# A change to a kernel

A Trainium2 kernel in raw Bass. Each change is traced through the code before it is run; then its result is given, and at the end why.

## The inputs

From the reference program:

~~~python
kernel_name = 'mk_adaln_ffn_d1_seqx_r8_f404a4'
~~~

The reference program's inputs, by name, type and shape:

~~~text
x: float32 [128, 32, 512]
cond_128: float32 [128, 128]
fside_S_0: float32 [32]
L0_cond_weight: float32 [32, 8, 9]
L0_cond_c_weight: float32 [32, 128]
L0_ffn_w_gate: float32 [1376, 512]
L0_ffn_w_up: float32 [1376, 512]
L0_ffn_w_down: float32 [512, 1376]
~~~

## The kernel

This version passes the check below. Parts that the changes do not touch are left out, as marked.

~~~python
from contextlib import ExitStack
import concourse.bass as bass
from concourse import mybir
ALU = mybir.AluOpType
ACT = mybir.ActivationFunctionType
F32 = mybir.dt.float32
BF16 = mybir.dt.bfloat16
I16 = mybir.dt.int16
AX_X = mybir.AxisListType.X
P = 128
QMAX = 127.0
SMALLEST_SCALE = 1e-8
MAGIC = 12582912.0
LOW = 0x4200
PAD = 4
STEP = 8
FIRST = 2
SECOND = 5
QUARTER_STEP = 4
def adaln_ffn(nc, x, x_first, x_slabs, x_quads, cond_ctx_bias, taps, quad_taps, w_gate_up, w_down, out):
    N, C, L = x.shape
    CI = P // (2 * STEP)
    GROUPS = C // CI
    INTER = w_down.shape[1]
    assert N == P and CI == 8 and L == 512
    KT = L // P
    JT = -(-INTER // P)
    TAIL = INTER - (JT - 1) * P
    assert w_gate_up.shape == (JT * P, 2, L)
    SPAN = 512 // CI
    SPANS = L // SPAN
    SLOTS = GROUPS * SPANS
    PAIRS = SPANS // 2
    BLOCKS = (SPAN + 2 * PAD) // STEP
    REACH = STEP + 2 * PAD
    BAND = CI * REACH
    NEW = SPAN // STEP
    SLAB_BLOCKS = PAIRS * NEW + 1
    SLAB = SLAB_BLOCKS * N
    HALVES = (slice(0, P // 2), slice(P // 2, P))
    assert BLOCKS == NEW + 1
    QUADS = SPANS // 4
    QUAD_BLOCKS = (SPAN + 2 * PAD) // QUARTER_STEP
    QUAD_REACH = QUARTER_STEP + 2 * PAD
    QUAD_BAND = CI * QUAD_REACH
    QUARTERS = tuple(slice(P // 4 * r, P // 4 * (r + 1)) for r in range(4))
    QUAD_PIECES = ((0, QUAD_BLOCKS // 2), (QUAD_BLOCKS // 2, QUAD_BLOCKS))
    LAST_GROUP = GROUPS - 1
    assert x_slabs.shape == (GROUPS - 1, P, SLAB) and x_first.shape == (P, BAND + FIRST * N)
    assert x_quads.shape == (P, QUADS * QUAD_BLOCKS * N)
    assert taps.shape == (P, (GROUPS - 2) * BAND) and quad_taps.shape == (P, QUAD_BAND)
    TPG = CI * P
    TILES = C
    PIECES = ((0, 512), (512, 512), (1024, INTER - 1024))
    NP = len(PIECES)
    LAST_PARTS = ((0, 256), (256, 416), (416, L))
    H_BUFS, SG_BUFS, HQ_BUFS, HQT_BUFS, XO_BUFS, YQ_BUFS, WDQ_BUFS = 3, 2, 2, 6, 4, 4, 2
    LAG = 4
    LATE = 8
    W_SLOTS = 10
    LAST_BY_DVE = 864
    LAST = TILES - 1
    ENDING = TILES - 2
    assert ENDING == 30
    FRONT = 8
    IN_FOURS = 2 * SPANS + 4
    with ExitStack() as ctx:
        def sb(name, shape, dt=F32):
            return ctx.enter_context(nc.sbuf_tensor(name, shape, dt))
        def sem(name):
            return ctx.enter_context(nc.semaphore(name))
        xq_mem = sb("xq_mem", [P, C * KT * N], BF16)
        wgu_t = sb("wgu_t", [P, 2, KT, INTER], BF16)
        wd_t = sb("wd_t", [P, JT, L], BF16)
        wd_scale_row = sb("wd_scale_row", [P, L])
        gu_scale_row = sb("gu_scale_row", [P, 2, INTER])
        sg_mem = sb("sg_mem", [P, SG_BUFS * INTER])
        slab0_taps0 = sb("slab0_taps0", [P, BAND + SLAB])
        slab1 = sb("slab1", [P, QUADS * QUAD_BLOCKS * N])
        y_mem = sb("y_mem", [P, CI * L])
        h_mem = sb("h_mem", [P, H_BUFS * INTER])
        hq_mem = sb("hq_mem", [P, (HQ_BUFS + HQT_BUFS) * (JT * P // 2) + 2 * L])
        yq_mem = sb("yq_mem", [P, YQ_BUFS * L], BF16)
        xo_mem = sb("xo_mem", [P, XO_BUFS * L])
        band_rest = sb("band_rest", [P, (GROUPS - 2) * BAND])
        quad_band = sb("quad_band", [P, QUAD_BAND])
        ident = sb("ident", [P, P])
# ... lines 88 to 98 left out
        d_inv = sb("d_inv", [P, KT])
        y_part = sb("y_part", [P, 2, CI, SPANS // 2])
        y_max = sb("y_max", [P, 2, CI + 1])
        x_scale_mem = sb("x_scale", [P, GROUPS, 3, 4])
# ... lines 103 to 112 left out
        def pair_blocks(k):
            g, i = divmod(k, PAIRS)
            return slabs[g % 2][:, NEW * i:NEW * i + BLOCKS, :]
        def new_words(k):
            i = k % PAIRS
            return slice(N * (NEW * i + (1 if i else 0)), N * (NEW * i + BLOCKS))
        def x_scale_of(i):
            g, c = divmod(i, CI)
            return x_scale_mem[:, g, c // 3, c % 3:c % 3 + 1]
        def band(g):
            words = band_rest[:, BAND * (g - 1):BAND * g] if g else slab0_taps0[:, 0:BAND]
            return words.rearrange("p (c o) -> p c o", c=CI)
        xq_t = xq_mem[:, :].rearrange("p (g k t) -> p g k t", g=GROUPS, k=KT)
        y_early = xq_mem[:, 2 * CI * KT * N:].bitcast(F32)
        y = [(y_early if g == 1 else y_mem[:, :]).rearrange("p (c l) -> p c l", c=CI) for g in range(GROUPS)]
        yq = yq_mem[:, :].rearrange("p (c l) -> p c l", c=YQ_BUFS)
        W_WORDS = 2 * L
        W_LOW = 6
        assert W_LOW * W_WORDS <= hq_mem.shape[1] and (W_SLOTS - W_LOW) * W_WORDS <= h_mem.shape[1]
        w_in = [(hq_mem[:, W_WORDS * s:W_WORDS * (s + 1)] if s < W_LOW else
                 h_mem[:, W_WORDS * (s - W_LOW):W_WORDS * (s - W_LOW + 1)]).rearrange("p (m l) -> p m l", m=2)
                for s in range(W_SLOTS)]
        def low_half(words):
            return words.bitcast(BF16).rearrange("p (l h) -> p h l", h=2)[:, 0, :]
        W_LAST = hq_mem.shape[1] - INTER
        assert W_LAST >= W_WORDS * 5
        wd_in = [slab0[:, INTER * i:INTER * (i + 1)] for i in range(KT - 1)] + [hq_mem[:, W_LAST:]]
        HQ_WORDS = JT * P // 2
# ... lines 141 to 145 left out
        hq_t = [hq_mem[:, b * HQ_WORDS:(b + 1) * HQ_WORDS].bitcast(BF16).rearrange("p (j n) -> p j n", n=P)
                for b in range(HQ_BUFS, HQ_BUFS + HQT_BUFS)]
        last_out = sg[(TILES - 2) % SG_BUFS][:, 0:L]
        down_out = hq_mem[:, (HQ_BUFS + HQT_BUFS) * HQ_WORDS:].rearrange("p (b l) -> p b l", b=2)
        xo = xo_mem[:, :].rearrange("p (c l) -> p c l", c=XO_BUFS)
        assert LATE * L <= SLAB and LATE % XO_BUFS == 0
        xo_late = slab0[:, 0:LATE * L].rearrange("p (c l) -> p c l", c=LATE)
        def xo_of(i):
            return xo[:, i % XO_BUFS, :] if i < TILES - LATE else xo_late[:, i - (TILES - LATE), :]
        banks = [ctx.enter_context(nc.psum_tensor(f"bank{i}", [P, 512], F32)) for i in range(8)]
# ... lines 156 to 158 left out
        def conv_bank(q):
            return banks[(6, 7, 4, 5)[q % 4] if q < FRONT or q >= IN_FOURS else (6, 7)[q % 2]]
        def conv_before(q):
            return q - 2 if FRONT + 2 <= q < IN_FOURS + 2 else q - 4
        BY_ACT = [2, 4, 5] + list(range(8, 18)) + list(range(19, 32, 2))
        BY_DVE = [q for q in range(SLOTS) if q not in BY_ACT]
        def halves(bank):
            return bank[:, :].bitcast(BF16)
        small_in = sem("small_in")
        first_in = sem("first_in")
# ... lines 169 to 189 left out
        xq_turned = sem("xq_turned")
        xq_copied = sem("xq_copied")
        gu_max_ready = sem("gu_max_ready")
        gu_scale_ready = sem("gu_scale_ready")
# ... lines 194 to 203 left out
        wd_row_turned = sem("wd_row_turned")
        wd_row_copied = sem("wd_row_copied")
        pad_zero = sem("pad_zero")
        gate_done = sem("gate_done")
# ... lines 208 to 223 left out
        down_scaled = sem("down_scaled")
        out_ready = sem("out_ready")
        residual_in = [sem(f"residual_in{t}") for t in range(XO_BUFS)]
        late_residuals_in = sem("late_residuals_in")
        late_stored = sem("late_stored")
        last_down_done = sem("last_down_done")
        last_down_scaled = sem("last_down_scaled")
        stored = [sem(f"stored{t}") for t in range(XO_BUFS)]
        ROW_PARTS = ((0, 4), (4, 8), (8, JT))
        XQ_USES = [("scales", 0, 0), ("scales", 0, 1), ("tokens", 0, 0), ("scales", 1, 0), ("scales", 1, 1),
                   ("scales", 2, 0), ("scales", 2, 1)]
        XQ_BANKS = [gate_bank[0], gate_bank[1], gate_bank[0], gate_bank[1], up_bank[1], down_bank[1], down_bank[0]]
        W_LATE = 6
        BY_PE = 2
        def use(kind, part, m):
            return XQ_USES.index((kind, part, m))
        def xq_bank_of(n):
            return XQ_BANKS[n]
        def w_bank_of(j):
            return w_bank[j % 2] if j < W_LATE else down_bank[j % 2]
        LOOP = 7
        PAIRS_AT = {7: 9}
        FOURS_AT = {9: 2 * PAIRS + 2, 17: 3 * PAIRS, 19: 3 * PAIRS + 2}
        CHANNELS_AT = {7: [10, 11], 8: [12, 13], 9: [14, 15]}
        CHANNELS_AT.update({first + i: [c + 2 * i, c + 2 * i + 1]
                            for first, c in ((13, 2 * CI), (22, 3 * CI)) for i in range(CI // 2)})
        LOADS_AT = {7: 10, 8: 11, 11: 12, 13: 13, 15: 14, 17: 15}
        def spans_at(i, by):
            first = 2 * FOURS_AT.get(i, PAIRS_AT.get(i, 0))
            n = 4 if i in FOURS_AT else 2 if i in PAIRS_AT else 0
            return [q for q in range(first, first + n) if q in by]
        def down_bank_of(i):
            return banks[6 + i % 2] if TILES - 3 <= i < TILES - 1 else down_bank[i % 2]
        def conv_bank_free(engine, q):
            if q in BY_ACT:
                engine.wait_ge(conv_copied, BY_ACT.index(q) + 1)
            else:
                engine.wait_ge(y_ready, BY_DVE.index(q) + 1)
        def y_free(engine, g):
            engine.wait_ge(yq_ready, CI * (1 if g == 2 else 3) - BY_PE)
            engine.wait_ge(xq_turned, use("tokens", 0, 0) + 1)
        def rows(j):
            return P if j < JT - 1 else TAIL
        block = ctx.enter_context(nc.Block())
        @block.sync
        def _(sp):
            def load_first():
                sp.dma_start(slab0_taps0[:, 0:BAND + FIRST * N], x_first).then_inc(first_in, 16)
            def load_third():
                words = slice(SECOND * N, BLOCKS * N)
                sp.dma_start(slab0[:, words], x_slabs[0, :, words]).then_inc(pair_in[0], 16)
            def load_pair(k):
                g, i = divmod(k, PAIRS)
                if i == 0 and g == 2:
                    sp.wait_ge(wdq_ready, KT - 1)
                words = new_words(k)
                sp.dma_start(slab_words[g % 2][:, words], x_slabs[g, :, words]).then_inc(pair_in[k], 16)
            def load_quad_piece(k):
                j, i = divmod(k - LAST_GROUP * PAIRS, 2)
                if j == 0 and i == 0:
                    sp.wait_ge(conv_done, 2 * SPANS)
                words = slice(N * (QUAD_BLOCKS * j + QUAD_PIECES[i][0]), N * (QUAD_BLOCKS * j + QUAD_PIECES[i][1]))
                sp.dma_start(slab1[:, words], x_quads[:, words]).then_inc(pair_in[k], 16)
            def load_taps_of_group_1():
                sp.dma_start(band_rest[:, 0:BAND], taps[:, 0:BAND]).then_inc(taps_1_in, 16)
            def load_other_taps():
                sp.dma_start(band_rest[:, BAND:], taps[:, BAND:]).then_inc(taps_rest_in, 16)
                sp.dma_start(quad_band[:, :], quad_taps).then_inc(quad_taps_in, 16)
            def load_w(j):
                if j >= W_SLOTS:
                    sp.wait_ge(w_turned, j - W_SLOTS + 1)
                sp.dma_start(w_in[j % W_SLOTS], w_gate_up[P * j:P * (j + 1), :, :])\
                    .then_inc(w_tile_in[j % W_SLOTS], 16)
            def load_w_down(o):
                if o == KT - 1:
                    sp.wait_ge(w_turned, 6)
                else:
                    sp.wait_ge(conv_done, SPANS)
                sp.dma_start(wd_in[o], w_down[P * o:P * (o + 1), :]).then_inc(wd_tile_in[o], 16)
            def turn_w_down(o):
                sp.wait_ge(wdq_ready, o + 1)
                sp.dma_start_transpose(wd_t[:, :, P * o:P * (o + 1)], wdq[o % WDQ_BUFS])\
                    .then_inc(wd_turned[o % WDQ_BUFS], 16)
            def turn_yq(n):
                g, c = divmod(n, CI)
                sp.wait_ge(yq_ready, n - BY_PE + 1)
                sp.dma_start_transpose(xq_t[:, g, :, P * c:P * (c + 1)], yq[:, n % YQ_BUFS, :])\
                    .then_inc(yq_turned[n % YQ_BUFS], 16)
            def load_residual(i):
                if i < XO_BUFS:
                    for b in range(WDQ_BUFS):
                        sp.wait_ge(wd_turned[b], 16 * KT // WDQ_BUFS)
                sp.dma_start(xo[:, i % XO_BUFS, :], x[:, i, :]).then_inc(residual_in[i % XO_BUFS], 16)
            def turn_hq(i):
                sp.wait_ge(hq_ready, i + 1)
                if i == 0:
                    sp.wait_ge(pad_zero, WDQ_BUFS + HQ_BUFS)
                if i == TILES - 1:
                    sp.wait_ge(last_hq_ready, 1)
                if i >= HQT_BUFS:
                    sp.wait_ge(down_done, i - HQT_BUFS + 1)
                sp.dma_start_transpose(hq_t[i % HQT_BUFS], hq[i % HQ_BUFS]).then_inc(hq_turned[i % HQT_BUFS], 16)
            def load_late_residuals():
                sp.wait_ge(conv_done, 3 * SPANS)
                sp.dma_start(xo_late, x[:, TILES - LATE:TILES, :]).then_inc(late_residuals_in, 16)
            def store(i):
                sp.wait_ge(out_ready, i + 1)
                sp.dma_start(out[:, i, :], xo_of(i))\
                    .then_inc(stored[i % XO_BUFS] if i < TILES - LATE else late_stored, 16)
            def store_end_of_last():
                cols = slice(*LAST_PARTS[2])
                sp.wait_ge(last_ready[2], 1)
                sp.dma_start(out[:, TILES - 1, cols], xo_of(TILES - 1)[:, cols]).then_inc(late_stored, 16)
            def next_residual(i):
                if XO_BUFS <= i < TILES - LATE:
                    sp.wait_ge(stored[i % XO_BUFS], 16 * (i // XO_BUFS))
                    load_residual(i)
            load_first()
            load_third()
            load_pair(1)
            load_pair(2)
            load_w(0)
            load_pair(3)
            load_w(1)
            load_taps_of_group_1()
            load_pair(4)
            load_w(2)
            load_w(3)
            load_w(4)
            load_pair(5)
            load_w(5)
            load_w(6)
            load_pair(6)
            load_w(7)
            load_w(8)
            load_w(9)
            load_w(10)
            load_pair(7)
            load_w_down(0)
            load_w_down(1)
            load_w_down(2)
            load_w_down(3)
            load_other_taps()
            turn_yq(2)
            turn_yq(3)
            turn_yq(4)
            turn_w_down(0)
            turn_yq(5)
            turn_yq(6)
            turn_w_down(1)
            turn_w_down(2)
            load_pair(8)
            turn_hq(0)
            turn_w_down(3)
            turn_yq(7)
            turn_hq(1)
            load_pair(9)
            turn_hq(2)
            turn_hq(3)
            load_residual(2)
            load_residual(3)
            load_residual(0)
            turn_hq(4)
            load_residual(1)
            turn_yq(8)
            store(0)
            turn_hq(5)
            next_residual(4)
            turn_yq(9)
            store(1)
            for i in range(LOOP, ENDING + 1):
                if i in LOADS_AT:
                    if LOADS_AT[i] < LAST_GROUP * PAIRS:
                        load_pair(LOADS_AT[i])
                    else:
                        load_quad_piece(LOADS_AT[i])
                if i == 15:
                    load_late_residuals()
                for n in CHANNELS_AT.get(i - 1, []):
                    turn_yq(n)
                store(i - LAG - 1)
# ... lines 405 to 414 left out
            for b in range(XO_BUFS):
                sp.wait_ge(stored[b], 16 * ((TILES - LATE) // XO_BUFS))
            sp.wait_ge(late_stored, 16 * (LATE + len(LAST_PARTS) - 1))
        @block.gpsimd
        def _(pool):
# ... lines 420 to 425 left out
            def round_w(j):
                r = rows(j)
                pool.wait_ge(gu_inv_ready, j + 1)
                for m in range(2):
                    wj = w_in[j % W_SLOTS][0:r, m, :]
                    last = pool.tensor_scalar(wj, wj, gu_inv[0:r, j, m:m + 1], MAGIC + LOW, ALU.mult, ALU.add)
                last.then_inc(w_rounded, 1)
            def convert_down(o):
                pool.wait_ge(d_rounded, o + 1)
                if o >= WDQ_BUFS:
                    pool.wait_ge(wd_turned[o % WDQ_BUFS], 16 * (o // WDQ_BUFS))
                pool.tensor_scalar(wdq[o % WDQ_BUFS][:, 0:INTER], wd_in[o], -MAGIC, 1.0, ALU.add, ALU.mult)\
                    .then_inc(wdq_ready, 1)
            def convert_y(n):
                g, c = divmod(n, CI)
                pool.wait_ge(y_rounded, n + 1)
                if n >= BY_PE + YQ_BUFS:
                    pool.wait_ge(yq_turned[n % YQ_BUFS], 16 * ((n - BY_PE) // YQ_BUFS))
                pool.tensor_scalar(yq[:, n % YQ_BUFS, :], y[g][:, c, :], -MAGIC, 1.0, ALU.add, ALU.mult)\
                    .then_inc(yq_ready, 1)
            for b in range(WDQ_BUFS):
                pool.memset(wdq[b][:, INTER:JT * P], 0.0).then_inc(pad_zero, 1)
            def shift_span(q):
                g, i = divmod(q, SPANS)
                span = y[g][:, :, SPAN * i:SPAN * (i + 1)]
                pool.wait_ge(shift_ready, 1)
                pool.wait_ge(conv_copied, BY_ACT.index(q) + 1)
                pool.tensor_tensor(span, span, shift[:, CI * g:CI * (g + 1)].unsqueeze(2).broadcast_to([P, CI, SPAN]),
                                   ALU.add).then_inc(y_shifted, 1)
            def scale_silu(i, p):
                at, n = PIECES[p]
                s = sg[i % SG_BUFS][:, at:at + n]
                if i == 0:
                    pool.wait_ge(xq_copied, use("scales", p, 1) + 1)
                pool.wait_ge(silu_done, NP * i + p + 1)
                pool.tensor_tensor(s, s, gu_scale_row[:, 1, at:at + n], ALU.mult).then_inc(silu_scaled, 1)
            def add_residual(i):
                if i < TILES - LATE:
                    pool.wait_ge(residual_in[i % XO_BUFS], 16 * (i // XO_BUFS + 1))
                else:
                    pool.wait_ge(late_residuals_in, 16)
                pool.wait_ge(down_scaled, i + 1)
                pool.tensor_tensor(xo_of(i), xo_of(i), down_out[:, i % 2, :], ALU.add).then_inc(out_ready, 1)
            def add_middle_of_last():
                cols = slice(*LAST_PARTS[1])
                pool.wait_ge(last_down_scaled, 2)
                pool.tensor_tensor(xo_of(LAST)[:, cols], xo_of(LAST)[:, cols], last_out[:, cols], ALU.add)\
                    .then_inc(last_ready[1], 1)
            def clear_pads():
                pool.wait_ge(w_turned, JT)
                for b in range(HQ_BUFS):
                    pool.memset(hq[b][:, INTER:JT * P], 0.0).then_inc(pad_zero, 1)
            shift_span(2)
            shift_span(4)
            shift_span(5)
            round_w(0)
            round_w(1)
            shift_span(8)
            shift_span(9)
            round_w(2)
            round_w(3)
            round_w(4)
            round_w(5)
            shift_span(10)
            round_w(6)
            round_w(7)
# ... lines 492 to 496 left out
            convert_y(4)
            shift_span(11)
            clear_pads()
            scale_silu(0, 0)
# ... lines 501 to 508 left out
            scale_silu(2, 1)
            convert_y(6)
            convert_down(1)
            scale_silu(2, 2)
            convert_down(2)
            scale_silu(3, 0)
            scale_silu(3, 1)
            scale_silu(3, 2)
            convert_down(3)
            scale_silu(4, 0)
            scale_silu(4, 1)
            convert_y(7)
            scale_silu(4, 2)
            scale_silu(5, 0)
            scale_silu(5, 1)
            shift_span(12)
            shift_span(13)
            shift_span(14)
            shift_span(15)
            shift_span(16)
            shift_span(17)
            scale_silu(5, 2)
            scale_silu(6, 0)
            scale_silu(6, 1)
            scale_silu(6, 2)
            add_residual(0)
            add_residual(1)
            convert_y(8)
            convert_y(9)
            for i in range(LOOP, ENDING):
                scale_silu(i, 0)
                add_residual(i - LAG - 1)
                scale_silu(i, 1)
                for q in spans_at(i, BY_ACT):
                    shift_span(q)
                scale_silu(i, 2)
                for n in CHANNELS_AT.get(i, []):
                    convert_y(n)
            add_residual(25)
            scale_silu(30, 0)
            scale_silu(30, 1)
            scale_silu(30, 2)
            scale_silu(31, 0)
# ... lines 552 to 560 left out
        def _(act):
# ... lines 562 to 564 left out
            act.activation(silu_trial[:, :], ones[:, 0:1], ACT.Silu)
            def copy_span(q):
                g, i = divmod(q, SPANS)
                if g >= 2 and q == min(p for p in BY_ACT if p // SPANS == g):
                    y_free(act, g)
                act.wait_ge(conv_done, q + 1)
                act.activation(y[g][:, :, SPAN * i:SPAN * (i + 1)],
                               conv_bank(q)[:, :].rearrange("p (c l) -> p c l", c=CI), ACT.Copy).then_inc(conv_copied, 1)
            def round_y(n):
                g, c = divmod(n, CI)
                yc = y[g][:, c, :]
                act.wait_ge(x_inv_ready, g + 1)
                act.activation(yc, yc, ACT.Copy, bias=MAGIC + (LOW if n < BY_PE else 0), scale=x_inv[:, g, c:c + 1])\
                    .then_inc(y_rounded, 1)
            def round_down(o):
                act.wait_ge(d_inv_ready, o + 1)
                act.activation(wd_in[o], wd_in[o], ACT.Copy, bias=MAGIC, scale=d_inv[:, o:o + 1])\
                    .then_inc(d_rounded, 1)
            def copy_gate_up(j):
                r = rows(j)
                act.wait_ge(w_turned, j + 1)
                src = w_bank_of(j)[:, :].bitcast(I16).rearrange("p (m k r) -> p m k r", m=2, k=KT)
                act.activation(wgu_t[:, :, :, P * j:P * j + r].rearrange("p m k r -> p (m k) r"),
                               src[:, :, :, 0:r].rearrange("p m k r -> p (m k) r"), ACT.Copy, bias=-float(LOW))\
                    .then_inc(w_copied, 1)
            def copy_xq(n):
                kind, part, m = XQ_USES[n]
                act.wait_ge(xq_turned, n + 1)
                bank = xq_bank_of(n)
                if kind == "scales":
                    first, last = P * ROW_PARTS[part][0], min(P * ROW_PARTS[part][1], INTER)
                    act.activation(gu_scale_row[:, m, first:last], bank[:, 0:last - first], ACT.Copy).then_inc(xq_copied, 1)
                else:
                    act.activation(xq_t[:, 0, :, 2 * P * m:2 * P * (m + 1)],
                                   bank[:, :].bitcast(I16).rearrange("p (k t) -> p k t", k=KT), ACT.Copy,
                                   bias=-float(LOW)).then_inc(xq_copied, 1)
            def copy_down_row():
                act.wait_ge(wd_row_turned, 1)
                act.activation(wd_scale_row[:, :], down_bank[1][:, :], ACT.Copy).then_inc(wd_row_copied, 1)
            def silu(i, p):
                at, n = PIECES[p]
                s = sg[i % SG_BUFS][:, at:at + n]
                act.wait_ge(gate_scaled, NP * i + p + 1)
                act.activation(s, s, ACT.Silu, scale=x_scale_of(i)).then_inc(silu_done, 1)
            def round_h(i):
                hi = h[i % H_BUFS][:, LAST_BY_DVE if i == TILES - 1 else 0:]
                act.wait_ge(h_inv_ready, i + 1)
                act.activation(hi, hi, ACT.Copy, bias=MAGIC, scale=h_inv[:, i:i + 1]).then_inc(h_rounded, 1)
            def convert_h(i):
                act.wait_ge(h_rounded, i + 1)
                if i >= HQ_BUFS:
                    act.wait_ge(hq_turned[(i - HQ_BUFS) % HQT_BUFS], 16 * ((i - HQ_BUFS) // HQT_BUFS + 1))
                first = LAST_BY_DVE if i == TILES - 1 else 0
                act.activation(hq[i % HQ_BUFS][:, first:INTER], h[i % H_BUFS][:, first:], ACT.Copy, bias=-MAGIC)\
                    .then_inc(hq_ready, 1)
            copy_span(2)
            copy_span(4)
            copy_span(5)
            copy_span(8)
            copy_span(9)
            copy_gate_up(0)
            copy_gate_up(1)
# ... lines 627 to 630 left out
            round_y(2)
            copy_span(10)
            copy_span(11)
            copy_gate_up(2)
            copy_gate_up(3)
# ... lines 636 to 639 left out
            round_y(4)
            copy_span(12)
            copy_span(13)
            copy_gate_up(6)
            copy_gate_up(7)
# ... lines 645 to 666 left out
            silu(3, 1)
            copy_span(14)
            copy_span(15)
            round_h(0)
            convert_h(0)
            silu(3, 2)
            silu(4, 0)
            silu(4, 1)
            round_down(3)
            silu(4, 2)
            silu(5, 0)
            round_y(7)
            silu(5, 1)
            round_h(1)
            convert_h(1)
            round_h(2)
            round_h(3)
            copy_down_row()
            convert_h(2)
            convert_h(3)
            copy_span(16)
            copy_span(17)
            round_h(4)
            silu(5, 2)
            silu(6, 0)
            silu(6, 1)
            convert_h(4)
            silu(6, 2)
            round_h(5)
            convert_h(5)
            round_y(8)
            round_y(9)
            for i in range(LOOP, ENDING):
                silu(i, 0)
                silu(i, 1)
                round_h(i - 1)
                for q in spans_at(i, BY_ACT):
                    copy_span(q)
                silu(i, 2)
                convert_h(i - 1)
                for n in CHANNELS_AT.get(i, []):
                    round_y(n)
            silu(30, 0)
            silu(30, 1)
# ... lines 711 to 720 left out
            for part in range(2):
                cols = slice(*LAST_PARTS[part])
                act.wait_ge(last_ready[part], 1)
                act.dma_start(out[:, TILES - 1, cols], xo_of(TILES - 1)[:, cols]).then_inc(late_stored, 16)
        @block.vector
        def _(dve):
            def scale_of(top, scale, top_ready, scale_ready, n):
                dve.wait_ge(top_ready, n)
                dve.tensor_scalar(scale, top, 1.0 / QMAX, SMALLEST_SCALE, ALU.mult, ALU.max).then_inc(scale_ready, 1)
            def inverse_of(scale, inv, scale_ready, inv_ready, n):
                dve.wait_ge(scale_ready, n)
                dve.reciprocal(inv, scale).then_inc(inv_ready, 1)
            def weights_top(j):
                r = rows(j)
                dve.wait_ge(w_tile_in[j % W_SLOTS], 16 * (j // W_SLOTS + 1))
                dve.tensor_reduce(gu_max[0:r, j, 0:2], w_in[j % W_SLOTS][0:r, :, :], AX_X, ALU.max,
                                  apply_absolute_value=True).then_inc(gu_max_ready, 1)
            def weights_scale(j, n):
                for k in range(j, j + n):
                    r = rows(k)
                    dve.wait_ge(gu_max_ready, k + 1)
                    dve.tensor_scalar(gu_scale_mem[0:r, k, :, 0:3], gu_max[0:r, k, :], 1.0 / QMAX, SMALLEST_SCALE,
                                      ALU.mult, ALU.max).then_inc(gu_scale_ready, 1)
            def weights_inverse(j, n):
                r = rows(j)
                dve.wait_ge(gu_scale_ready, j + n)
                dve.reciprocal(gu_inv[0:r, j:j + n, :], gu_scale[0:r, j:j + n, :]).then_inc(gu_inv_ready, n)
            def down_top(o):
                dve.wait_ge(wd_tile_in[o], 16)
                dve.tensor_reduce(d_max[:, o:o + 1], wd_in[o], AX_X, ALU.max,
                                  apply_absolute_value=True).then_inc(d_max_ready, 1)
            def down_scale(o):
                scale_of(d_max[:, o:o + 1], d_scale[:, o:o + 1], d_max_ready, d_scale_ready, o + 1)
            def down_inverse(o):
                inverse_of(d_scale[:, o:o + 1], d_inv[:, o:o + 1], d_scale_ready, d_inv_ready, o + 1)
            def make_shift():
                dve.wait_ge(small_in, 16)
                dve.wait_ge(ctx_done, 1)
                dve.tensor_tensor(shift[:, :], xq_bank[0][:, 0:C], small_sb[:, N + C:N + 2 * C],
                                  ALU.add).then_inc(shift_ready, 1)
            def add_shift(q):
                g, i = divmod(q, SPANS)
                if g >= 2 and q == min(p for p in BY_DVE if p // SPANS == g):
                    y_free(dve, g)
                dve.wait_ge(shift_ready, 1)
                dve.wait_ge(conv_done, q + 1)
                dve.tensor_tensor(y[g][:, :, SPAN * i:SPAN * (i + 1)],
                                  conv_bank(q)[:, :].rearrange("p (c l) -> p c l", c=CI),
                                  shift[:, CI * g:CI * (g + 1)].unsqueeze(2).broadcast_to([P, CI, SPAN]),
                                  ALU.add).then_inc(y_ready, 1)
            def fold_y(q):
                g, i = divmod(q, SPANS)
                for p in (q - 1, q):
                    if p in BY_ACT:
                        dve.wait_ge(y_shifted, BY_ACT.index(p) + 1)
                    else:
                        dve.wait_ge(y_ready, BY_DVE.index(p) + 1)
                dve.tensor_reduce(y_part[:, g % 2, :, i // 2:i // 2 + 1], y[g][:, :, SPAN * (i - 1):SPAN * (i + 1)],
                                  AX_X, ALU.max, apply_absolute_value=True).then_inc(y_part_ready, 1)
            def group_top(g):
                dve.wait_ge(y_part_ready, SPANS // 2 * (g + 1))
                dve.tensor_reduce(y_max[:, g % 2, 0:CI], y_part[:, g % 2, :, :], AX_X, ALU.max).then_inc(y_max_ready, 1)
            def group_scale(g):
                scale_of(y_max[:, g % 2, :], x_scale_mem[:, g, :, 0:3], y_max_ready, x_scale_ready, g + 1)
            def group_inverse(g):
                inverse_of(x_scale_mem[:, g, :, 0:3], x_inv[:, g, :], x_scale_ready, x_inv_ready, g + 1)
            def scale_gate(i, p):
                at, n = PIECES[p]
                if i == 0:
                    dve.wait_ge(xq_copied, use("scales", p, 1) + 1)
                if i >= SG_BUFS:
                    dve.wait_ge(h_ready, NP * (i - SG_BUFS) + p + 1)
                dve.wait_ge(gate_done, NP * i + p + 1)
                dve.tensor_tensor(sg[i % SG_BUFS][:, at:at + n], gate_bank[(NP * i + p) % 2][:, 0:n], gu_scale_row[:, 0, at:at + n],
                                  ALU.mult).then_inc(gate_scaled, 1)
            def multiply_up(i, p):
                at, n = PIECES[p]
                if i >= H_BUFS:
                    dve.wait_ge(hq_ready, i - H_BUFS + 1)
                else:
                    dve.wait_ge(w_turned, W_LOW + (INTER * i + at + n - 1) // W_WORDS + 1)
                dve.wait_ge(up_done, NP * i + p + 1)
                dve.wait_ge(silu_scaled, NP * i + p + 1)
                dve.scalar_tensor_tensor(h[i % H_BUFS][:, at:at + n], up_bank[(NP * i + p) % 2][:, 0:n], x_scale_of(i),
                                         sg[i % SG_BUFS][:, at:at + n], ALU.mult, ALU.mult).then_inc(h_ready, 1)
            def token_top(i):
                dve.wait_ge(h_ready, NP * (i + 1))
                dve.tensor_reduce(h_max[:, i:i + 1], h[i % H_BUFS], AX_X, ALU.max, apply_absolute_value=True)\
                    .then_inc(h_max_ready, 1)
            def last_top(part, first, end):
                dve.wait_ge(h_ready, NP * LAST + end)
                at, to = PIECES[first][0], sum(PIECES[end - 1])
                dve.tensor_reduce(last_tops[:, part:part + 1], h[LAST % H_BUFS][:, at:to], AX_X, ALU.max,
                                  apply_absolute_value=True).then_inc(last_tops_ready, 1)
            def join_last_tops():
                dve.wait_ge(last_tops_ready, 2)
                dve.tensor_reduce(h_max[:, LAST:TILES], last_tops[:, :], AX_X, ALU.max).then_inc(h_max_ready, 1)
            def token_scale(i):
                scale_of(h_max[:, i:i + 1], h_scale[:, i:i + 1], h_max_ready, h_scale_ready, i + 1)
            def token_inverse(i):
                inverse_of(h_scale[:, i:i + 1], h_inv[:, i:i + 1], h_scale_ready, h_inv_ready, i + 1)
            def token_scales(i):
                token_top(i)
                token_scale(i)
                token_inverse(i)
            def scale_down(i):
                if i == 0:
                    dve.wait_ge(wd_row_copied, 1)
                if i >= 2:
                    dve.wait_ge(out_ready, i - 1)
                dve.wait_ge(down_done, i + 1)
                dve.scalar_tensor_tensor(down_out[:, i % 2, :], down_bank_of(i)[:, :], h_scale[:, i:i + 1],
                                         wd_scale_row[:, :], ALU.mult, ALU.mult).then_inc(down_scaled, 1)
            def group_scales(g):
                group_top(g)
                group_scale(g)
                group_inverse(g)
            def last_round():
                hi = h[LAST % H_BUFS][:, 0:LAST_BY_DVE]
                dve.wait_ge(h_inv_ready, TILES)
                dve.tensor_scalar(hi, hi, h_inv[:, LAST:TILES], MAGIC, ALU.mult, ALU.add).then_inc(last_h_rounded, 1)
            def last_convert():
                dve.wait_ge(hq_turned[(LAST - HQ_BUFS) % HQT_BUFS], 16 * ((LAST - HQ_BUFS) // HQT_BUFS + 1))
                dve.wait_ge(last_h_rounded, 1)
                dve.tensor_scalar(hq[LAST % HQ_BUFS][:, 0:LAST_BY_DVE], h[LAST % H_BUFS][:, 0:LAST_BY_DVE], -MAGIC, 1.0,
                                  ALU.add, ALU.mult).then_inc(last_hq_ready, 1)
            def scale_last(part):
                cols = slice(*LAST_PARTS[part])
                dve.wait_ge(last_down_done, part + 1)
                dve.scalar_tensor_tensor(last_out[:, cols], last_bank[part][:, 0:cols.stop - cols.start],
                                         h_scale[:, LAST:TILES], wd_scale_row[:, cols], ALU.mult, ALU.mult)\
                    .then_inc(last_down_scaled, 1)
# ... lines 853 to 877 left out
            weights_scale(2, 2)
            fold_y(7)
            weights_inverse(2, 2)
            group_top(0)
# ... lines 882 to 897 left out
            weights_top(10)
            fold_y(9)
            weights_scale(10, 1)
            scale_gate(0, 0)
# ... lines 902 to 940 left out
            scale_gate(4, 2)
            token_scale(1)
            multiply_up(3, 0)
            multiply_up(3, 1)
            token_inverse(1)
            scale_gate(5, 0)
            multiply_up(3, 2)
            scale_gate(5, 1)
            scale_gate(5, 2)
            token_top(2)
            token_top(3)
            token_scale(2)
            token_scale(3)
            multiply_up(4, 0)
            token_inverse(2)
            token_inverse(3)
            fold_y(11)
            multiply_up(4, 1)
            multiply_up(4, 2)
            token_top(4)
            token_scale(4)
            scale_gate(6, 0)
            scale_gate(6, 1)
            multiply_up(5, 0)
            multiply_up(5, 1)
            token_inverse(4)
            scale_down(0)
            fold_y(13)
            fold_y(15)
            scale_gate(6, 2)
            multiply_up(5, 2)
            multiply_up(6, 0)
            token_top(5)
            multiply_up(6, 1)
            group_top(1)
            token_scale(5)
            token_inverse(5)
            group_scale(1)
            scale_down(1)
            group_inverse(1)
            fold_y(17)
            scale_down(2)
            for i in range(LOOP, ENDING):
                scale_gate(i, 0)
                multiply_up(i - 1, 2)
                scale_gate(i, 1)
                token_scales(i - 1)
                multiply_up(i, 0)
                if i not in FOURS_AT:
                    scale_down(i - LAG)
                scale_gate(i, 2)
                for q in spans_at(i, BY_DVE):
                    add_shift(q)
                multiply_up(i, 1)
                if i in FOURS_AT:
                    fold_y(2 * FOURS_AT[i] + 1)
                    scale_down(i - LAG)
                for q in spans_at(i - 1, range(SLOTS))[-1:]:
                    fold_y(q)
                for q in spans_at(i - 2, range(SLOTS))[-1:]:
                    if q % SPANS == SPANS - 1:
                        group_scales(q // SPANS)
            scale_gate(30, 0)
            multiply_up(29, 2)
# ... lines 1005 to 1032 left out
            scale_down(30)
            scale_last(0)
            add_part_of_last(0)
            scale_last(1)
            scale_last(2)
            add_part_of_last(2)
        @block.tensor
        def _(pe):
            def conv_pair(k):
                g, i = divmod(k, PAIRS)
                if k == 0:
                    pe.wait_ge(first_in, 16)
                else:
                    pe.wait_ge(pair_in[k], 16)
                if k == PAIRS:
                    pe.wait_ge(taps_1_in, 16)
                elif k == 2 * PAIRS:
                    pe.wait_ge(taps_rest_in, 16)
                if k >= 2:
                    for q in (2 * k, 2 * k + 1):
                        conv_bank_free(pe, conv_before(q))
                if k - 1 in FOURS_AT.values():
                    tile = next(i for i, first in FOURS_AT.items() if first == k - 1)
                    pe.wait_ge(down_scaled, tile - LAG)
                for b in range(BLOCKS):
                    if k == 0 and b == FIRST:
                        pe.wait_ge(second_in, 16)
                    if k == 0 and b == SECOND:
                        pe.wait_ge(pair_in[0], 16)
                    at = STEP * (b - 1)
                    lo, hi = max(at, 0), min(at + REACH, SPAN)
                    for q, half in zip((2 * k, 2 * k + 1), HALVES):
                        out_span = conv_bank(q)[:, :].rearrange("p (c l) -> p c l", c=CI)
                        last = pe.matmul(out_span[:, :, lo:hi], pair_blocks(k)[half, b, :],
                                         band(g)[half, :, lo - at:hi - at],
                                         start=(b == 0), stop=(b == BLOCKS - 1), skip_group_check=True)
                        if b == BLOCKS - 1:
                            last.then_inc(conv_done, 1)
            def conv_quad(tile):
                k = FOURS_AT[tile]
                j = (k - LAST_GROUP * PAIRS) // 2
                spans = range(2 * k, 2 * k + 4)
                for i in range(2):
                    pe.wait_ge(pair_in[k + i], 16)
                if j == 0:
                    pe.wait_ge(quad_taps_in, 16)
                for q in spans[0:2]:
                    conv_bank_free(pe, conv_before(q))
                pe.wait_ge(down_scaled, tile - LAG)
                for b in range(QUAD_BLOCKS):
                    at = QUARTER_STEP * b - 2 * PAD
                    lo, hi = max(at, 0), min(at + QUAD_REACH, SPAN)
                    for q, quarter in zip(spans, QUARTERS):
                        out_span = conv_bank(q)[:, :].rearrange("p (c l) -> p c l", c=CI)
                        last = pe.matmul(out_span[:, :, lo:hi], quads[quarter, j, b, :],
                                         quad_rows[quarter, :, lo - at:hi - at],
                                         start=(b == 0), stop=(b == QUAD_BLOCKS - 1), skip_group_check=True)
                        if b == QUAD_BLOCKS - 1:
                            last.then_inc(conv_done, 1)
            def turn_gate_up(j):
                r = rows(j)
                pe.wait_ge(w_rounded, j + 1)
                if W_LATE <= j < W_LATE + 2:
                    conv_bank_free(pe, FRONT - 2 + j - W_LATE)
                elif j >= 2:
                    pe.wait_ge(w_copied, j - 1)
                dst = halves(w_bank_of(j)).rearrange("p (m k r) -> p m k r", m=2, k=KT)
# ... lines 1100 to 1104 left out
            def spread(bank, column, n):
                for t in range(n):
                    last = pe.transpose(bank[:, P * t:P * (t + 1)], column(t).broadcast_to([P, P]), ident[:, :])
                return last
            def turn_xq(n):
                kind, part, m = XQ_USES[n]
                if n >= use("scales", 2, 0):
                    pe.wait_ge(w_copied, JT - 1 + n - use("scales", 2, 0))
                elif xq_bank_of(n) is up_bank[1]:
                    pe.wait_ge(w_copied, W_LATE)
                elif n >= 2:
                    pe.wait_ge(xq_copied, n - 1)
                elif n == 0:
                    pe.wait_ge(shift_ready, 1)
                bank = xq_bank_of(n)
                if kind == "scales":
                    first, last = ROW_PARTS[part]
                    pe.wait_ge(gu_scale_ready, last)
                    for j in range(first, last):
                        r = rows(j)
                        turned = pe.transpose(bank[:, P * (j - first):P * (j - first) + r],
                                              gu_scale[0:r, j, m:m + 1].broadcast_to([r, P]), ident[0:r, 0:r])
                    turned.then_inc(xq_turned, 1)
                else:
                    pe.wait_ge(y_rounded, BY_PE)
                    dst = halves(bank).rearrange("p (k c n) -> p k c n", k=KT, c=2)
# ... lines 1131 to 1135 left out
            def turn_down_row():
                pe.wait_ge(d_scale_ready, KT)
                pe.wait_ge(xq_copied, use("scales", 2, 0) + 1)
                spread(down_bank[1], lambda t: d_scale[:, t:t + 1], KT).then_inc(wd_row_turned, 1)
            def run_empty(bank, n, width=P):
                for _ in range(n):
                    pe.matmul(bank[:, 0:width], ones[:, 0:P], ones[:, 0:width], start=True, stop=True)
            def multiply_ctx():
                pe.wait_ge(small_in, 16)
                pe.matmul(xq_bank[0][:, 0:C], small_sb[:, 0:N], small_sb[:, N:N + C], start=True, stop=True)\
                    .then_inc(ctx_done, 1)
            def gate_or_up(i, m, p):
                bank, done, free = ((gate_bank, gate_done, gate_scaled), (up_bank, up_done, h_ready))[m]
                at, cols = PIECES[p]
                n = NP * i + p
                if n >= 2:
                    pe.wait_ge(free, n - 1)
                elif m:
                    pe.wait_ge(w_copied, W_LATE - 1 + n)
                    if n == 1:
                        pe.wait_ge(xq_copied, use("scales", 1, 1) + 1)
                else:
                    pe.wait_ge(xq_copied, use(("tokens", "scales")[n], n, 0) + 1)
                if i < BY_PE:
                    pe.wait_ge(xq_copied, use("tokens", 0, 0) + 1)
                    pe.wait_ge(w_copied, ROW_PARTS[p][1])
                elif p == 0:
                    pe.wait_ge(yq_turned[i % YQ_BUFS], 16 * ((i - BY_PE) // YQ_BUFS + 1))
                g, c = divmod(i, CI)
                for k in range(KT):
                    last = pe.matmul(bank[n % 2][:, 0:cols], xq_t[:, g, k, P * c:P * (c + 1)],
                                     wgu_t[:, m, k, at:at + cols], start=(k == 0), stop=(k == KT - 1))
                last.then_inc(done, 1)
            def down(i):
                pe.wait_ge(hq_turned[i % HQT_BUFS], 16 * (i // HQT_BUFS + 1))
                if i == 0:
                    for b in range(WDQ_BUFS):
                        pe.wait_ge(wd_turned[b], 16 * KT // WDQ_BUFS)
                    pe.wait_ge(xq_copied, use("scales", 2, 1) + 1)
                elif i == 1:
                    pe.wait_ge(wd_row_copied, 1)
                elif i < TILES - 3:
                    pe.wait_ge(down_scaled, i - 1)
                for tile, first in FOURS_AT.items():
                    if i + LAG in (tile, tile + 1):
                        conv_bank_free(pe, 2 * first + 2 + i % 2)
                if TILES - 3 <= i:
                    conv_bank_free(pe, SLOTS - 4 + i % 2)
                for j in range(JT):
                    r = rows(j)
                    last = pe.matmul(down_bank_of(i)[:, :], hq_t[i % HQT_BUFS][0:r, j, :], wd_t[0:r, j, :],
                                     start=(j == 0), stop=(j == JT - 1))
                last.then_inc(down_done, 1)
            def down_last(part):
                i = TILES - 1
                at, to = LAST_PARTS[part]
                if part == 0:
                    pe.wait_ge(hq_turned[i % HQT_BUFS], 16 * (i // HQT_BUFS + 1))
                    pe.wait_ge(gate_scaled, NP * TILES)
                for j in range(JT):
                    r = rows(j)
                    last = pe.matmul(last_bank[part][:, 0:to - at], hq_t[i % HQT_BUFS][0:r, j, :],
                                     wd_t[0:r, j, at:to], start=(j == 0), stop=(j == JT - 1))
                last.then_inc(last_down_done, 1)
            run_empty(conv_bank(3), 7, 512)
            pe.wait_ge(ident_step, 4)
            conv_pair(0)
            multiply_ctx()
            conv_pair(1)
            conv_pair(2)
            conv_pair(3)
            run_empty(up_bank[1], 12)
            conv_pair(4)
            run_empty(up_bank[1], 6)
            turn_gate_up(0)
# ... lines 1211 to 1213 left out
            turn_xq(1)
            conv_pair(5)
            turn_gate_up(2)
            turn_gate_up(3)
            turn_xq(2)
            conv_pair(6)
            turn_gate_up(4)
            turn_gate_up(5)
# ... lines 1222 to 1226 left out
            turn_gate_up(7)
            conv_pair(7)
            turn_gate_up(8)
            turn_gate_up(9)
# ... lines 1231 to 1246 left out
            gate_or_up(3, 0, 0)
            gate_or_up(1, 1, 2)
            gate_or_up(3, 0, 1)
            gate_or_up(3, 0, 2)
            gate_or_up(2, 1, 0)
            gate_or_up(2, 1, 1)
            gate_or_up(4, 0, 0)
            gate_or_up(2, 1, 2)
            gate_or_up(4, 0, 1)
            gate_or_up(4, 0, 2)
            gate_or_up(3, 1, 0)
            gate_or_up(3, 1, 1)
            gate_or_up(5, 0, 0)
            gate_or_up(5, 0, 1)
            gate_or_up(3, 1, 2)
            gate_or_up(4, 1, 0)
            gate_or_up(5, 0, 2)
            gate_or_up(6, 0, 0)
            gate_or_up(6, 0, 1)
            gate_or_up(4, 1, 1)
            conv_pair(8)
            gate_or_up(4, 1, 2)
            down(0)
            gate_or_up(5, 1, 0)
            gate_or_up(5, 1, 1)
            down(1)
            gate_or_up(5, 1, 2)
            gate_or_up(6, 1, 0)
            gate_or_up(6, 0, 2)
            down(2)
            gate_or_up(6, 1, 1)
            gate_or_up(6, 1, 2)
            for i in range(LOOP, ENDING):
                gate_or_up(i, 0, 0)
                gate_or_up(i, 0, 1)
                gate_or_up(i, 1, 0)
                if i in FOURS_AT:
                    if FOURS_AT[i] < LAST_GROUP * PAIRS:
                        conv_pair(FOURS_AT[i])
                        conv_pair(FOURS_AT[i] + 1)
                    else:
                        conv_quad(i)
                else:
                    down(i - LAG)
                if i in PAIRS_AT:
                    conv_pair(PAIRS_AT[i])
                gate_or_up(i, 0, 2)
                gate_or_up(i, 1, 1)
                gate_or_up(i, 1, 2)
                if i in FOURS_AT:
                    down(i - LAG)
            gate_or_up(30, 0, 0)
            gate_or_up(30, 0, 1)
            gate_or_up(30, 1, 0)
            gate_or_up(30, 0, 2)
            gate_or_up(31, 0, 0)
            gate_or_up(30, 1, 1)
            gate_or_up(31, 0, 1)
            gate_or_up(31, 0, 2)
            gate_or_up(30, 1, 2)
            gate_or_up(31, 1, 0)
            down(26)
            gate_or_up(31, 1, 1)
            gate_or_up(31, 1, 2)
            down(27)
            down(28)
            down(29)
# ... lines 1314 to 1317 left out
def kernel(x, cond_128, fside_S_0, L0_cond_weight, L0_cond_c_weight, L0_ffn_w_gate, L0_ffn_w_up, L0_ffn_w_down):
# ... lines 1319 to 1361 left out
    args = [nc.dram_tensor(n, a.shape, mybir.dt.from_np(a.dtype), kind="ExternalInput").ap() for n, a in arrays.items()]
    out = nc.dram_tensor("out", arrays["x"].shape, F32, kind="ExternalOutput").ap()
    adaln_ffn(nc, *args, out)
    r = run_bass_kernel_spmd(nc, [arrays], core_ids=[0])
    return r.results[0]["out"]
~~~

## The check

Each version is built for the chip and then run in the instruction-level simulator with its race detector on. The run must end, and the outputs must be finite and agree with the reference within bounds. A version can fail by a data race, a semaphore race, a deadlock, NaN or inf, wrong values, a read of memory that it has not written, or a refusal by the build. The simulator fills memory that was never written with NaN and refuses most reads of bytes that still belong to an earlier tile.

## Change 1, to the kernel above

~~~diff
--- before.py
+++ after.py
@@ -63,7 +63,7 @@
     ENDING = TILES - 2
     assert ENDING == 30
     FRONT = 8
-    IN_FOURS = 2 * SPANS + 4
+    IN_FOURS = 2 * SPANS
     with ExitStack() as ctx:
         def sb(name, shape, dt=F32):
             return ctx.enter_context(nc.sbuf_tensor(name, shape, dt))
@@ -242,16 +242,13 @@
         def w_bank_of(j):
             return w_bank[j % 2] if j < W_LATE else down_bank[j % 2]
         LOOP = 7
-        PAIRS_AT = {7: 9}
-        FOURS_AT = {9: 2 * PAIRS + 2, 17: 3 * PAIRS, 19: 3 * PAIRS + 2}
+        FOURS_AT = {7: 2 * PAIRS + 2, 17: 3 * PAIRS, 19: 3 * PAIRS + 2}
         CHANNELS_AT = {7: [10, 11], 8: [12, 13], 9: [14, 15]}
         CHANNELS_AT.update({first + i: [c + 2 * i, c + 2 * i + 1]
                             for first, c in ((13, 2 * CI), (22, 3 * CI)) for i in range(CI // 2)})
-        LOADS_AT = {7: 10, 8: 11, 11: 12, 13: 13, 15: 14, 17: 15}
+        LOADS_AT = {7: 11, 11: 12, 13: 13, 15: 14, 17: 15}
         def spans_at(i, by):
-            first = 2 * FOURS_AT.get(i, PAIRS_AT.get(i, 0))
-            n = 4 if i in FOURS_AT else 2 if i in PAIRS_AT else 0
-            return [q for q in range(first, first + n) if q in by]
+            return [q for q in range(2 * FOURS_AT[i], 2 * FOURS_AT[i] + 4) if q in by] if i in FOURS_AT else []
         def down_bank_of(i):
             return banks[6 + i % 2] if TILES - 3 <= i < TILES - 1 else down_bank[i % 2]
         def conv_bank_free(engine, q):
@@ -373,11 +370,12 @@
             turn_w_down(1)
             turn_w_down(2)
             load_pair(8)
+            load_pair(9)
             turn_hq(0)
             turn_w_down(3)
             turn_yq(7)
             turn_hq(1)
-            load_pair(9)
+            load_pair(10)
             turn_hq(2)
             turn_hq(3)
             load_residual(2)
@@ -527,6 +525,7 @@
             shift_span(15)
             shift_span(16)
             shift_span(17)
+            shift_span(19)
             scale_silu(5, 2)
             scale_silu(6, 0)
             scale_silu(6, 1)
@@ -686,6 +685,7 @@
             convert_h(3)
             copy_span(16)
             copy_span(17)
+            copy_span(19)
             round_h(4)
             silu(5, 2)
             silu(6, 0)
@@ -959,6 +959,7 @@
             multiply_up(4, 2)
             token_top(4)
             token_scale(4)
+            add_shift(18)
             scale_gate(6, 0)
             scale_gate(6, 1)
             multiply_up(5, 0)
@@ -980,6 +981,7 @@
             group_inverse(1)
             fold_y(17)
             scale_down(2)
+            fold_y(19)
             for i in range(LOOP, ENDING):
                 scale_gate(i, 0)
                 multiply_up(i - 1, 2)
@@ -1051,6 +1053,9 @@
                 if k >= 2:
                     for q in (2 * k, 2 * k + 1):
                         conv_bank_free(pe, conv_before(q))
+                if k == 2 * PAIRS + 1:
+                    pe.wait_ge(xq_copied, use("scales", 2, 1) + 1)
+                    pe.wait_ge(wd_row_copied, 1)
                 if k - 1 in FOURS_AT.values():
                     tile = next(i for i, first in FOURS_AT.items() if first == k - 1)
                     pe.wait_ge(down_scaled, tile - LAG)
@@ -1171,11 +1176,10 @@
                 if i == 0:
                     for b in range(WDQ_BUFS):
                         pe.wait_ge(wd_turned[b], 16 * KT // WDQ_BUFS)
-                    pe.wait_ge(xq_copied, use("scales", 2, 1) + 1)
-                elif i == 1:
-                    pe.wait_ge(wd_row_copied, 1)
-                elif i < TILES - 3:
+                elif 2 <= i < TILES - 3:
                     pe.wait_ge(down_scaled, i - 1)
+                if i < 2:
+                    conv_bank_free(pe, 2 * SPANS + 2 + i)
                 for tile, first in FOURS_AT.items():
                     if i + LAG in (tile, tile + 1):
                         conv_bank_free(pe, 2 * first + 2 + i % 2)
@@ -1265,6 +1269,7 @@
             gate_or_up(6, 0, 1)
             gate_or_up(4, 1, 1)
             conv_pair(8)
+            conv_pair(9)
             gate_or_up(4, 1, 2)
             down(0)
             gate_or_up(5, 1, 0)
@@ -1288,8 +1293,6 @@
                         conv_quad(i)
                 else:
                     down(i - LAG)
-                if i in PAIRS_AT:
-                    conv_pair(PAIRS_AT[i])
                 gate_or_up(i, 0, 2)
                 gate_or_up(i, 1, 1)
                 gate_or_up(i, 1, 2)
~~~

### Trace

1. Hunks in the diff's order.
- `IN_FOURS` goes from 20 to 16 (SPANS = 8, PAIRS = 4, GROUPS = 4); it alters `conv_bank` and `conv_before`.
- `PAIRS_AT` goes; `FOURS_AT` is {7: 10, 17: 12, 19: 14}. `LOADS_AT` loads pair 11 at tile 7. `spans_at` is rewritten.
- SP: `load_pair(9)` and `load_pair(10)` move earlier (slab0, pair_in[9], pair_in[10]).
- Pool, ACT, DVE: `shift_span(19)`, `copy_span(19)`, `add_shift(18)` and `fold_y(19)` are added before the loop.
- PE: `conv_pair(9)` runs right after `conv_pair(8)`, with waits on xq_copied and wd_row_copied. `down(0)` and `down(1)` lose those two waits and gain `conv_bank_free(18 + i)`. The loop loses the `PAIRS_AT` call.

2. Banks. `conv_bank` now gives q = 8..15 banks 6,7; q = 16,17 banks 6,7; q = 18,19 banks 4,5; q = 20..23 banks 6,7,4,5. `conv_before` uses q-2 for 10..17 and q-4 otherwise. q = 16 waits for 14 (bank 6) and 17 for 15 (bank 7). q = 20,21 wait for 16,17, and 22,23 for 18,19: the same banks. q = 18 waits for 14, which is bank 6 and not bank 4, so that wait does not protect bank 4. The earlier users of 4 and 5 need another line.

3. What used banks 4 and 5 before q = 18,19? `turn_gate_up` with j >= 6 uses `down_bank[j % 2]`; the wait for spans 6 and 7 there matches banks 4 and 5 to `down_bank[0]` and `[1]`. Then come `turn_xq` 5 and 6 and `turn_down_row`. `turn_xq(5)` and `(6)` wait for w_copied JT-1 and JT, so all weight copies are done once those are copied. The new line `pe.wait_ge(xq_copied, use("scales", 2, 1) + 1)` is a wait for 7, all XQ uses, and `pe.wait_ge(wd_row_copied, 1)` covers the row in bank 5. Both stand before the first matmul of pair 9. Since they precede `down(0)` on PE, the waits removed from `down` are still met.

4. Can the wait on wd_row_copied close a cycle? ACT reaches `copy_down_row()` after `round_h(3)`, which needs h_inv_ready 4, so DVE `token_inverse(3)`. DVE before that has `multiply_up(3, 2)` and `multiply_up(4, 0)`; their matmuls `gate_or_up(3, 1, 2)` and `(4, 1, 0)` stand before `conv_pair(8)` on PE. `multiply_up(4, 0)` wants hq_ready 2, from `convert_h(1)`, which ACT runs before `copy_down_row`. `scale_gate(5, 2)` wants gate_done 18, also before the pair. `silu(5, 1)` needs `scale_gate(5, 1)`, earlier on DVE than `token_top(2)`. `turn_down_row` itself is in left-out lines; no printed PE line from `gate_or_up(3, 0, 0)` up to `down(0)` calls it, and the printed lines show no cycle.

5. Data for pair 9. `load_pair(9)` writes slab0 words 9N..17N, over parts of the w_down tiles `wd_in[0]` and `wd_in[1]`. It has no wait of its own since i = 1. On SP it follows `load_pair(8)`, whose `sp.wait_ge(wdq_ready, KT - 1)` waits for 3 conversions, the last readers of `wd_in[0..2]`. Group 0 convolutions were awaited by conv_done 8 in `load_w_down`. Pair 10 (17N..25N) and pair 11 (25N..33N) follow the same queue. Each pair has its own semaphore, and pair 9's shared block 8 belongs to pair 8, which PE already awaited.

6. `add_shift(18)` writes y[2], the memory of y[0]. Is it free? 18 is the least of BY_DVE in group 2, so `y_free(dve, 2)` runs: yq_ready 6 (channels 2..7) and xq_turned 3. `convert_y(7)` on Pool follows `scale_silu(4, 1)` and needs `round_y(7)`, which ACT runs before `silu(5, 1)`; neither waits for DVE past this place. `copy_span(19)` follows 16 on ACT, which made the same wait.

7. Counts. BY_DVE = 0,1,3,6,7,18,20,...: index of 18 is 5, and `add_shift(18)` is the sixth. BY_ACT index of 19 is 13, and `copy_span(19)` is the fourteenth, after 17 and before 21. Pool keeps the same order. `fold_y(19)` waits y_ready 6 and y_shifted 14 and fills column 1 of `y_part[:, 0]`; group 0's top was taken much earlier on DVE.

8. Does the new `down(0)` wait hang? It needs y_ready 6, so `add_shift(18)`. DVE before that has `multiply_up(4, 2)`, fed by `gate_or_up(4, 1, 2)`, which PE issues before `down(0)`. `down(1)` needs `copy_span(19)`. ACT before that has `convert_h(3)`, needing hq_turned[0] from `turn_hq(0)`; SP precedes it only with `load_pair(8)` and `(9)`. `round_h(4)` comes after span 19 and needs `token_inverse(4)`, after `multiply_up(5, 0)` and `(5, 1)`; both matmuls stand before `down(1)`. Their silu_scaled 16 and 17 come from Pool before its span shifts. `scale_silu(5, 2)` waits behind `shift_span(19)`, which only needs ACT. No cycle.

9. Tile 7. PE runs gate (7,0), (7,1), up (7,0), then pairs 10 and 11. Pair 11 waits `down_scaled` 3: downs 0..2 are scaled before the loop, so banks 4 and 5 are empty of them. `load_pair(11)` heads SP's i = 7 trip; before it `store(1)` needs `add_residual(1)`, and `turn_yq(9)` needs `convert_y(9)`, both before Pool's loop. Then `down(3)` waits for 22 + 1 = 23 in bank 5, its own bank; `down(4)` waits for 22 in bank 4.

10. DVE in tile 7: `add_shift(20)`, `(22)`, `multiply_up(7, 1)`, `fold_y(21)`, `scale_down(3)`. Pool's `shift_span(21)` follows `scale_silu(7, 1)`; ACT's copy follows `round_h(6)`, fed by `token_scales(6)` ahead on DVE. `multiply_up(7, 1)` needs the up matmul issued after the pairs, whose h_ready 21 comes from `multiply_up(6, 2)`. `scale_down(3)` needs out_ready 2, met. Tile 8 folds 23; tile 9 runs `group_scales(2)`, y_part_ready 12 = 4 + 4 + 4. Tile 13 first rounds channel 16, later than that.

11. Later trips. Tile 8's `scale_down(4)` needs out_ready 3, from `add_residual(2)` in Pool's tile 7. Tile 9 is now an ordinary tile: `down(5)` on PE and `scale_down(5)` on DVE both take the non-FOURS branch. `conv_quad(17)` waits for 20,21 and down_scaled 13; 22,23 were freed through `down(4)` and `down(3)`. `load_late_residuals` still waits conv_done 24, met earlier. SP's left-out loop lines are unchanged by the diff.

12. Operands: the added calls reuse existing forms; Pool touches only SBUF y and shift, and ACT and DVE read PSUM. PSUM collisions are per bank and quadrant by the Trainium skill's PSUM page. The reads of banks 4 and 5 for spans 18 and 19 are separated from `down(0)` and `down(1)` by `conv_bank_free(pe, 2 * SPANS + 2 + i)`.

13. Weighing: no printed line shows a fault. The riskiest new access is pair 9's write to banks 4 and 5, closed by the two waits under `if k == 2 * PAIRS + 1`. The remaining risk is a cycle through left-out issue orders, so the forecast is that the version passes.

Verdict before the run: it passes the check (chance of passing: 90 in 100).

### Result

The version passed the check.

## Why change 1 passed

A near version deadlocked:

~~~text
DeadlockException: Deadlock detected!
simulate(): machine quiescent with 35 timeline(s) still parked — deadlock:
  core 0 I-1022: parked on SemWait { wait: SyncWait { sync_type: semaphore, id: 179, ant_name: Some("h_inv_ready"), wait_mode: sem_ge_imm, wait_value: Some(5), wait_reg: None }, receive_overhead_ns: 8 }
  core 0 I-127: parked on SemWait { wait: SyncWait { sync_type: semaphore, id: 187, ant_name: Some("hq_ready"), wait_mode: sem_ge_imm, wait_value: Some(5), wait_reg: None }, receive_overhead_ns: 0 }
[cut]
~~~

From that version to this one:

~~~diff
--- before.py
+++ after.py
@@ -960,4 +960,5 @@
             token_top(4)
             token_scale(4)
+            add_shift(18)
             scale_gate(6, 0)
             scale_gate(6, 1)
@@ -965,5 +966,4 @@
             multiply_up(5, 1)
             token_inverse(4)
-            add_shift(18)
             scale_down(0)
             fold_y(13)
~~~

The riskiest point is the new wait in `down(0)`: `conv_bank_free(pe, 2 * SPANS + 2 + i)` means `y_ready` 6, which only `add_shift(18)` supplies. The deciding rule comes from the code: each engine meets its waits in its own issue order, so whatever precedes `add_shift(18)` on DVE must not need a matmul that PE issues after `down(0)`.

Here `add_shift(18)` follows `token_scale(4)`. The last matmul needed before it is `gate_or_up(4, 1, 2)`, for `multiply_up(4, 2)`, and PE issues that just before `down(0)`. `conv_pair(9)`, which feeds span 18, is earlier still.

The near version had `add_shift(18)` after `token_inverse(4)`, so behind `multiply_up(5, 0)`. That waits for `up_done` 16 from `gate_or_up(5, 1, 0)`, which PE issues after `down(0)`. `down(0)` waited for `add_shift(18)`: a cycle. `token_inverse(4)` then never ran. The wait on `h_inv_ready` 5 (I-1022) is likely `round_h(4)`, and the wait on `hq_ready` 5 (I-127) likely `turn_hq(4)`. Both are downstream; the printed part of the message does not show the PE and DVE pair.

Banks 4 and 5 are kept safe by the `xq_copied` and `wd_row_copied` waits before pair 9.

On a chip. No chip run of this version is shown, and a pass in the simulator leaves that open.

The trace in hindsight. The forecast was right. Step 8 decided it: it set `add_shift(18)` against `down(0)` and found `gate_or_up(4, 1, 2)` issued first, the relation the near version broke. Step 8 is false in "SP precedes it only with `load_pair(8)` and `(9)`": `turn_yq(2)` to `turn_yq(6)` and `turn_w_down(0)` to `turn_w_down(2)` also stand before `turn_hq(0)`, with waits on `yq_ready` and `wdq_ready`. Step 8 is also false in "needing hq_turned[0] from `turn_hq(0)`": `HQ_BUFS` is 2, so `convert_h(3)` waits for `hq_turned[1]`, from `turn_hq(1)`, and SP issues `turn_hq(0)`, `turn_w_down(3)` and `turn_yq(7)` before that as well; `convert_h(2)` is the one that waits for `hq_turned[0]`. The recounted numbers `y_ready` 6, fourteenth copy for span 19, and `xq_copied` 7 hold. Steps 3 and 4 rested partly on left-out lines for `turn_down_row` and the bank names; the pass settles the doubt about a cycle through them in the simulator.

To carry over. When a bank moves to a span whose release gates a matmul, list every DVE instruction ahead of that release and check that each one's producing matmul is issued on PE before the gated one.
